# A change to a kernel

A Trainium2 kernel in raw Bass for eight cores. Each change is traced through the code before it is run; then its result is given, and at the end why.

## The inputs

From the reference program:

~~~python
kernel_name = 'mk_prb_d1_jaxref_2048_5a4065'
def setup_inputs(seed: int = 0):
    np.random.seed(seed)
    _w = jnp.asarray
    def _L0_attn_setup():
        import jax, jax.numpy as jnp
        import numpy as np
        NUM_HEADS = 16
        LN_EPS = 1e-05
        def _rope(x):
            S, D = (x.shape[-2], x.shape[-1])
            rot = D // 2
            inv_freq = 1.0 / 10000.0 ** (jnp.arange(0, rot, 2, dtype=jnp.float32) / rot)
            ang = jnp.arange(S, dtype=jnp.float32)[:, None] * inv_freq[None, :]
            ang = jnp.repeat(ang, 2, axis=-1)
            cos, sin = (jnp.cos(ang), jnp.sin(ang))
            xr, xp = (x[..., :rot], x[..., rot:])
            x1, x2 = (xr[..., 0::2], xr[..., 1::2])
            rot_half = jnp.stack((-x2, x1), axis=-1).reshape(xr.shape)
            xr = xr * cos + rot_half * sin
            return jnp.concatenate([xr, xp], axis=-1)
        key = jax.random.key(seed)
        k1, k2, k3 = jax.random.split(key, 3)
        B, S, D = (4, 2048, 2048)
        X = jax.random.normal(k1, (B, S, D), dtype=jnp.float32)
        ln_w = jnp.ones((D,), dtype=jnp.float32)
        ln_b = jnp.zeros((D,), dtype=jnp.float32)
        W_in = jax.random.normal(k2, (D, 3 * D), dtype=jnp.float32) * 0.02
        W_out = jax.random.normal(k3, (D, D), dtype=jnp.float32) * 0.02
        return {'X': X, 'ln_w': ln_w, 'ln_b': ln_b, 'W_in': W_in, 'W_out': W_out}
    _L0_attn_in = _L0_attn_setup()
    def _L0_ffn_setup():
        import jax, jax.numpy as jnp
        import numpy as np
        ZERO_POINT = 128.0
        def _dequant(wq, scale):
            return (wq.astype(jnp.float32) - ZERO_POINT) * scale[:, None]
        key = jax.random.key(seed)
        ks = jax.random.split(key, 7)
        H, I = (2048, 8192)
        B, S = (2, 2048)
        hidden_state = jax.random.normal(ks[0], (B, S, H), dtype=jnp.float32)
        gate_w = jax.random.randint(ks[1], (I, H), 0, 256, dtype=jnp.int32)
        up_w = jax.random.randint(ks[2], (I, H), 0, 256, dtype=jnp.int32)
        down_w = jax.random.randint(ks[3], (H, I), 0, 256, dtype=jnp.int32)
        gate_scale = jax.random.uniform(ks[4], (I,), dtype=jnp.float32) * 0.02
        up_scale = jax.random.uniform(ks[5], (I,), dtype=jnp.float32) * 0.02
        down_scale = jax.random.uniform(ks[6], (H,), dtype=jnp.float32) * 0.02
        return {'hidden_state': hidden_state, 'gate_w': gate_w, 'gate_scale': gate_scale, 'up_w': up_w, 'up_scale': up_scale, 'down_w': down_w, 'down_scale': down_scale}
    _L0_ffn_in = _L0_ffn_setup()
    _d = {
        "L0_attn_X": _L0_attn_in["X"],
        "L0_attn_ln_w": _L0_attn_in["ln_w"],
        "L0_attn_ln_b": _L0_attn_in["ln_b"],
        "L0_attn_W_in": _L0_attn_in["W_in"],
        "L0_attn_W_out": _L0_attn_in["W_out"],
        "L0_ffn_gate_w": _L0_ffn_in["gate_w"],
        "L0_ffn_gate_scale": _L0_ffn_in["gate_scale"],
        "L0_ffn_up_w": _L0_ffn_in["up_w"],
        "L0_ffn_up_scale": _L0_ffn_in["up_scale"],
        "L0_ffn_down_w": _L0_ffn_in["down_w"],
        "L0_ffn_down_scale": _L0_ffn_in["down_scale"],
    }
    _x0 = _d["L0_attn_X"]
    _d["L0_attn_X"] = jax.random.normal(jax.random.fold_in(jax.random.key(seed), 1), (4, 2048, 2048), dtype=_x0.dtype)
    del _x0
    return _d
~~~

## The kernel

This version passes the check below. Parts that the changes do not touch are left out, as marked.

~~~python
import math
from contextlib import ExitStack
import numpy as np
import ml_dtypes
import concourse.bass as bass
import concourse.mybir as mybir
from concourse.bass_utils import run_bass_kernel_spmd
F32 = mybir.dt.float32
BF16 = mybir.dt.bfloat16
AF = mybir.ActivationFunctionType
ALU = mybir.AluOpType
AX = mybir.AxisListType
BF = ml_dtypes.bfloat16
B, S, D, NH, DH, II = 4, 2048, 2048, 16, 128, 8192
ND = D // 128
# ... lines 16 to 19 left out
SCALE = 1.0 / math.sqrt(DH)
EPS = 1e-5
INV_D = 1.0 / D
# ... lines 23 to 30 left out
TILES = [tiles_of(p) for p in range(8)]
PLACE = [{t: i for i, t in enumerate(ts)} for ts in TILES]
TURNS = [[t for t in ts if t[0][1:] == "R"] for ts in TILES]
SQUARES = [("Q", 0, 0), ("Q", 1, 0), ("K", 0, 0), ("K", 1, 0), ("K", 0, 1), ("K", 1, 1)]
# ... lines 35 to 38 left out
def plan_of(p):
    work = []
    for i, (kind, t) in enumerate(TILES[p]):
        work += [(0.5 if kind == "V" else 1.0, ("mm", i, c)) for c in range(ND)]
        if kind[1:] == "P":
            work.append((1.0, ("turn", i // 2)))
    total, done, steps = sum(w for w, _ in work), 0.0, [[] for _ in range(64)]
    for w, item in work:
        steps[min(63, int(64 * done / total))].append(item)
        done += w
    for j in range(12):
        steps[NORM_STEP[j]].append(("norm", j))
# ... lines 51 to 58 stand in the diff
PRODUCTS = [(1, 4), (3, 0), (0, 3), (4, 2), (2, 1), (5, 5), (6, 6)]
CASTS = [[[] for _ in range(64)] for _ in range(7)]
for _g in range(7):
    for _q in range(8):
        CASTS[_g][1 + 2 * _q].append(("w", 24 * (_g + 1) + 16 + _q))
        if _g < 6:
            CASTS[_g][17 + 2 * _q].append(("w", 24 * (_g + 2) + _q))
            CASTS[_g][41 + 2 * _q].append(("w", 24 * (_g + 2) + 8 + _q))
    for _q in range(10 if _g < 6 else 4):
# ... lines 68 to 74 stand in the diff
        d = {}
        def din(name, shape, dtype):
            d[name] = nc.dram_tensor(name, shape, dtype, kind="ExternalInput").ap()
        din("xb", [S, D], F32)
# ... lines 79 to 85 left out
        din("lnwc", [128, ND], F32)
        din("lnbc", [128, ND], F32)
        din("gscp", [128, NI], F32)
        din("uscp", [128, NI], F32)
        din("dsp", [4, 128, 512], F32)
# ... lines 91 to 97 stand in the diff
        d["ctxs"] = nc.dram_tensor("ctxs", [NH, 128, 1024], BF16, kind="Internal").ap()
        self.d = d
        def at(name, shape, dtype, offset):
            return nc.alloc_sbuf_tensor_at(name, shape, dtype, offset=offset)
# ... lines 102 to 105 left out
        self.rstd = at("rstd_sb", [128, NT], F32, c + 2816)
# ... lines 107 to 109 left out
        self.lnw = at("lnw_sb", [128, ND], F32, c + 3072)
        self.lnb = at("lnb_sb", [128, ND], F32, c + 3136)
        self.pm = at("pm_sb", [128, 128], BF16, c + 3200)
        self.idf = at("idf_sb", [128, 128], F32, c + 3456)
        self.ones_f = at("ones_f", [128, 128], F32, c + 3968)
        self.bst = at("bst", [128, 4, 4, 6], F32, c + 4480)
        self.mv = at("mv", [128, NT, 2], F32, c + 4864)
        self.lnv = at("lnv", [128, NT], F32, c + 4992)
        self.sqa = at("sqa", [128, NTO], F32, c + 5120)
        self.ln2 = at("ln2", [128, NTO], F32, c + 5248)
        self.ngm = at("ngm", [128, NT], F32, c + 5312)
        self.eps2_c = at("eps2_c", [128, 1], F32, c + 5376)
        self.sc = at("sc", [128, NT], F32, c + 5440)
# ... lines 123 to 128 left out
        self.xn2 = [at(f"xn2_{k}", [128, ND * 512], BF16, a + 16384 * k) for k in range(4)]
# ... lines 130 to 140 left out
        self.rb = at("rb", [128, 512], F32, 206592)
        self.rraw = [at(f"rraw{i}", [128, 512], BF16, 208640 + 1024 * i) for i in range(2)]
        self.ra = [at(f"ra{i}", [128, 512], F32, 210688 + 2048 * i) for i in range(2)]
        self.rs = at("rs", [128, 512], F32, 214784)
# ... lines 145 to 155 stand in the diff
        self.wob = [at(f"wob{i}", [128, 8192], BF16, o) for i, o in enumerate(wob_at)]
        self.xst = [at(f"xst{i}", [128, 512], F32, (161536, 136960)[i // 4] + 2048 * (i % 4)) for i in range(8)]
        self.hres = [at(f"hres{i}", [128, 2048], BF16, a + 4096 * i) for i in range(16)]
        self.wc = [at(f"wc{i}", [128, 7168], BF16, 87808 + 14336 * i) for i in range(2)]
        self.wr = [at(f"wr{i}", [128, 4096], BF16, 116480 + 8192 * i) for i in range(2)]
        self.sg = [at(f"sg{i}", [128, 2048], F32, 132864 + 8192 * i) for i in range(2)]
        self.su = at("su", [128, 2048], F32, 149248)
        self.sd = at("sd", [128, 512], F32, 157440)
        self.scg = at("scg", [128, 512], F32, 159488)
        self.sf = at("sf", [128, 512], F32, 227072)
        self.hring = [at(f"hring{i}", [128, 2048], BF16, 161536 + 4096 * i) for i in range(2)]
# ... lines 167 to 172 stand in the diff
        self.dtmp = [at(f"dtmp{i}", [128, 512], F32, 149248 + 2048 * i) for i in range(2)]
        self.dsc = [at(f"dsc{i}", [128, 512], F32, 153344 + 2048 * i) for i in range(2)]
        self.bank = [nc.alloc_psum_tensor(f"bank{i}", [128, 512], F32) for i in range(8)]
        b = self.bank
        self.pj = b[0:2]
        self.pst = b[2:6]
# ... lines 179 to 181 left out
        self.pmi = b[7]
        self.po = b[0:4]
        sem = lambda name: st.enter_context(nc.semaphore(name))
        self.s_const = [sem(f"s_const{i}") for i in range(6)]
# ... lines 186 to 189 left out
        self.s_mv = sem("s_mv")
        self.s_aself = sem("s_aself")
        self.s_vself = sem("s_vself")
        self.s_rs = sem("s_rs")
        self.s_ng = sem("s_ng")
# ... lines 195 to 208 stand in the diff
        self.s_ws = [sem(f"s_ws{i}") for i in range(2)]
        self.s_pj = sem("s_pj")
        self.s_ev = sem("s_ev")
        self.s_tu = sem("s_tu")
# ... lines 213 to 239 left out
        self.s_xl = sem("s_xl")
        self.s_bc = sem("s_bc")
# ... lines 242 to 264 left out
    def turned(self, p, tile):
        return 6 * p + TURNS[p].index(tile) + 1
    def sync(self, e):
        d = self.d
# ... lines 269 to 301 stand in the diff
        for i, (name, dst) in enumerate([("gscp", self.gsc), ("uscp", self.usc)]):
            e.dma_start(out=dst[:, :], in_=d[name][:, :]).then_inc(self.s_const[4 + i], 16)
        for g in range(7):
            for s in range(64):
# ... lines 306 to 326 left out
                    self.move_ctx(e, 12)
        for part in PARTS[-4:]:
            self.store_part(e, part)
        self.move_ctx(e, 13)
# ... lines 331 to 341 stand in the diff
        self.load_job(e, 1)
        e.wait_ge(self.s_po, 16)
        self.load_wob(e, 3)
        for j in range(2, NJ):
# ... lines 346 to 369 left out
    def load_x(self, e, t):
        e.dma_start(out=self.xt[t][:, :], in_=self.d["xb"][t * 128:(t + 1) * 128, :]).then_inc(self.s_ldx[t], 16)
    def load_w(self, e, j):
        for q in range(8):
            self.load_wpart(e, 8 * j + q)
    def load_wpart(self, e, n):
        self.load_part(e, ("w", n))
    def load_part(self, e, part):
        i, (kind, n) = RING[part], part
# ... lines 379 to 384 left out
        src = (self.d["wip"][n // 8, :, n % 8 * 512:(n % 8 + 1) * 512] if kind == "w"
# ... lines 386 to 389 left out
        e.wait_ge(self.s_woc, n + 1)
        e.dma_start(out=self.d["wobs"][n // 16, :, n % 16 * 512:(n % 16 + 1) * 512], in_=self.wst[n % 2][:, :]
                    ).then_inc(self.s_ws[n % 2], 16)
    def load_turns(self, e, t):
# ... lines 394 to 404 stand in the diff
                    ).then_inc(self.s_cd[h % 2], 16)
    def load_ctx(self, e, h):
        e.dma_start(out=self.ctxf[:, h * 1024:(h + 1) * 1024], in_=self.d["ctxs"][h, :, :]
                    ).then_inc(self.s_cl, 16)
    def move_ctx(self, e, h):
# ... lines 410 to 418 stand in the diff
        e.dma_start(out=self.wob[fg][:, :], in_=self.d["wobs"][fg, :, :]).then_inc(self.s_wob[fg], 16)
    def load_job(self, e, j):
        if j >= 2:
            e.wait_ge(self.s_pr, j - 1)
# ... lines 423 to 434 left out
        self.attn_tensor(e)
        self.out_tensor(e)
        self.gate_tensor(e)
        self.down_tensor(e)
# ... lines 439 to 453 stand in the diff
        self.pair_tensor(e, "K", 0)
        self.pair_tensor(e, "K", 1)
        e.wait_ge(self.s_wc, 24)
        self.values_tensor(e, 0)
# ... lines 458 to 463 left out
        for c in range(ND):
            self.chunks_tensor(e, 2, (c,))
# ... lines 466 to 471 left out
        for c in range(ND):
            self.chunks_tensor(e, 3, (c,))
# ... lines 474 to 479 left out
        self.values_tensor(e, 13)
        self.norm_tensor(e, 0, 8)
        self.norm_tensor(e, 0, 9)
        self.values_tensor(e, 14)
# ... lines 484 to 519 stand in the diff
                self.proj_tensor(e, 0, PLACE[0][kind + x, t], c)
        self.turn_tensor(e, 0, TURNS[0].index((kind + "R", t)))
    def values_tensor(self, e, t, quarter=None):
        for c in range(ND) if quarter is None else range(4 * quarter, 4 * quarter + 4):
            self.proj_tensor(e, 0, PLACE[0]["V", t], c)
    def proj_tensor(self, e, p, i, c):
        kind, t = TILES[p][i]
# ... lines 527 to 529 left out
        if kind == "V":
            m = e.matmul(self.pj[n % 2][:, 0:256],
                         self.xn2[t // 4][:, c * 512 + (t % 4) * 128:c * 512 + (t % 4) * 128 + 128],
                         self.wbf[2][:, c * 256:c * 256 + 256], start=(c == 0), stop=(c == ND - 1))
        else:
            half = 128 if kind[1] == "P" else 0
            m = e.matmul(self.pj[n % 2][:, :],
                         self.wbf[0 if kind[0] == "Q" else 1][:, c * 256 + half:c * 256 + half + 128],
                         self.xn2[t][:, c * 512:c * 512 + 512], start=(c == 0), stop=(c == ND - 1))
        if c == ND - 1:
            m.then_inc(self.s_pj, 1)
    def turn_tensor(self, e, p, r):
        n = 6 * p + r
        e.wait_ge(self.s_ev, self.evicted(p, TURNS[p][r]))
        if p == 0 and r == 0:
            e.wait_ge(self.s_const[3], 16)
# ... lines 546 to 551 left out
    def norm_tensor(self, e, p, j):
        e.wait_ge(self.s_sq, 6 * p + j // 2 + 1)
        if p == 0:
            if j in (9, 11):
                e.wait_ge(self.s_ts, 6)
            if j >= 9:
# ... lines 558 to 565 stand in the diff
            else:
                e.wait_ge(self.s_nr, 12 * p + (j if j == 11 else j - 1))
        elif j in (0, 5):
            e.wait_ge(self.s_rc, 4 * (p - 1) + (1 if j == 0 else 2))
# ... lines 570 to 573 left out
    def nbank(self, p, j):
        return self.ptu if (NORM_TURN[j] if p else j in (9, 11)) else self.pmi
    def attn_tensor(self, e):
        for n in range(64 * 8):
# ... lines 578 to 589 left out
            if g < 7:
                p = g + 1
                for what in PLAN[p][s]:
# ... lines 593 to 601 left out
                    elif what[0] == "turn":
# ... lines 603 to 605 left out
            else:
                for k, h in FILL[s]:
# ... lines 608 to 624 left out
    def den_tensor(self, e, u):
# ... lines 626 to 631 left out
        elif p < 8 and u % 4 in (1, 2):
            e.wait_ge(self.s_nr, 12 * p + (4 if u % 4 == 1 else 10))
        e.matmul(self.pmi[:, :], self.ones_f[:, :], self.es[u % 2][:, :], start=True, stop=True
# ... lines 635 to 678 left out
    def gate_tensor(self, e):
        e.wait_ge(self.s_bc, 5)
        for j in range(NJ):
            e.wait_ge(self.s_pr, j + 1)
            for i, (w, b) in enumerate(PRODUCTS):
                n = 7 * j + i
                if n >= 8:
                    self.taken_tensor(e, n - 8)
                elif n < 4:
                    e.wait_ge(self.s_poe, WHOLE[28 + n])
                for c in range(8):
                    m = e.matmul(self.bank[n % 8][:, :], self.wc[j % 2][:, w * 1024 + c * 128:w * 1024 + (c + 1) * 128],
                                 self.bc[b][:, c * 512:(c + 1) * 512], start=(c == 0), stop=(c == 7))
                m.then_inc(self.s_m, 1)
    def taken_tensor(self, e, n):
        j, i = n // 7, n % 7
        if i in (0, 2, 5, 6):
            e.wait_ge(self.s_sn, 4 * j + {0: 1, 2: 2, 5: 3, 6: 4}[i])
        else:
            e.wait_ge(self.s_c, 6 * j + {1: 4, 3: 3, 4: 6}[i])
    def down_tensor(self, e):
        for k in range(32):
# ... lines 701 to 708 left out
            for tb in range(8):
                if kk == 0 and q:
                    e.wait_ge(self.s_dv, 8 * (q - 1) + tb + 1)
                elif kk == 0:
# ... lines 713 to 719 left out
                elif tb == 7:
                    m.then_inc(self.s_dk, 1)
    def inner(self, block, tb):
        p, o = block // 2, block % 2 * 1024 + tb * 128
        rows = self.hres[p] if p < 16 else self.hback[p - 16] if p < 30 else self.hring[p % 2]
        return rows[:, o:o + 128]
# ... lines 726 to 728 left out
    def vector(self, e):
        for dst, val in ((self.ones_bb, 1.0), (self.ones_f, 1.0), (self.eps_c, EPS),
                         (self.eps2_c, EPS * EPS)):
            e.memset(dst[:, :], val).then_inc(self.s_vconst, 1)
        self.first_vector(e)
        self.attn_vector(e)
        self.out_vector(e)
        self.gate_vector(e)
# ... lines 737 to 752 stand in the diff
        self.turn_vector(e, 0, 2)
        self.stats_vector(e, 11)
        self.turn_vector(e, 0, 3)
        self.norm_vector(e, 0, 0)
        self.stats_vector(e, 12)
# ... lines 758 to 765 stand in the diff
        self.norm_vector(e, 0, 4)
        self.stats_vector(e, 14)
        self.odd_vector(e, 2, (13, 15))
        self.norm_vector(e, 0, 5)
        self.stats_vector(e, 15)
        self.turn_vector(e, 0, 4)
        self.norm_vector(e, 0, 6)
        self.odd_vector(e, 3, (1, 3))
        self.norm_vector(e, 0, 7)
        self.odd_vector(e, 3, (5, 7, 9, 11, 13, 15))
# ... lines 776 to 779 left out
    def stats_vector(self, e, t):
        e.wait_ge(self.s_ldx[t], 16)
        if t >= 4:
            e.wait_ge(self.s_mv, t - 3)
        for q in range(4):
            m = e.bn_stats(self.bst[:, t % 4, q, :], self.xt[t][:, q * 512:(q + 1) * 512])
        m.then_inc(self.s_bs, 1)
        e.wait_ge(self.s_bs, t + 1)
# ... lines 788 to 815 stand in the diff
        e.wait_ge(self.s_tu, n + 1)
        if n:
            e.wait_ge(self.s_ro, n)
# ... lines 819 to 821 left out
        dst, size = (self.q2[p % 2], 1024) if kind[0] == "Q" else (self.k2[p % 2], 2048)
        e.wait_ge(self.s_ta, n + 1)
        e.wait_ge(self.s_ts, n + 1)
        for h in range(2):
            m = e.tensor_add(dst[64 * h:64 * h + 64, h * size + t * 512:h * size + t * 512 + 512],
                             self.ra[n % 2][64 * h:64 * h + 64, :], self.rs[64 * h:64 * h + 64, :])
        m.then_inc(self.s_ro, 1)
    def norm_vector(self, e, p, j):
        kind, h, half = SQUARES[j // 2]
        o = (0 if kind == "Q" else 2 + 2 * half) + j % 2
        e.wait_ge(self.s_nm, 12 * p + j + 1)
        e.reduce_max(self.mx[:, h, o:o + 1], self.nbank(p, j)[:, :], axis=AX.X).then_inc(self.s_nr, 1)
    def bound_vector(self, e, p):
# ... lines 835 to 842 left out
        e.tensor_scalar(self.biasc[p % 2][:, :], self.qm[:, :], -0.5 * SCALE, None, ALU.mult).then_inc(self.s_bi, 1)
# ... lines 844 to 883 left out
    def scale_vector(self, e, u):
# ... lines 885 to 888 left out
        e.reciprocal(self.rb[:, :], self.pmi[:, :]).then_inc(self.s_rc, 1)
        e.wait_ge(self.s_rc, u + 1)
        e.wait_ge(self.s_av, 16 * u + 16)
        if g < 7:
            if g >= 2:
                e.wait_ge(self.s_cd[h % 2], 16 * (g - 1))
            dst, o = self.ctx[g % 2], h % 2 * 1024 + qg * 512
        else:
            dst, o = self.ctxf, h * 1024 + qg * 512
        e.tensor_mul(dst[:, o:o + 512], self.pcx[u % 2][:, :], self.rb[:, :]).then_inc(self.s_cx, 1)
    def out_vector(self, e):
# ... lines 900 to 909 left out
        e.tensor_scalar(self.r1p[:, 0:NTO], self.rstd[:, 0:NTO], 1.0, None, ALU.add)
        e.tensor_mul(self.nmr[:, 0:NTO], self.ngm[:, 0:NTO], self.rstd[:, 0:NTO]).then_inc(self.s_r1p, 1)
        e.wait_ge(self.s_po, 24)
        self.prep_first(e, 0)
        self.prep_second(e, 0)
    def rows_of_products(self, e, lo, hi):
        e.wait_ge(self.s_xl, 64)
        x1t, x2u, x1u, x2t = self.bc[0], self.bc[1], self.x1u, self.x2t
        for dst, one, two, op in ((2, x1t, x2u, ALU.add), (3, x1u, x2u, ALU.subtract), (4, x2t, x1t, ALU.subtract),
                                  (5, x1t, x1u, ALU.add), (6, x2t, x2u, ALU.add))[lo:hi]:
            e.tensor_tensor(self.bc[dst][:, :], one[:, :], two[:, :], op).then_inc(self.s_bc, 1)
    def prep_first(self, e, j):
        wr, wc = self.wr[j % 2], self.wc[j % 2]
        e.wait_ge(self.s_lw[j % 2], 16 * (j // 2 + 1))
        if 2 <= j <= NJ + 1:
            e.wait_ge(self.s_m, 7 * (j - 1))
        elif j > NJ and (j - NJ) % 8 == 1:
            e.wait_ge(self.s_dt, j - NJ - 1)
        elif j > NJ:
# ... lines 929 to 942 left out
    def gate_vector(self, e):
        for j in range(NJ):
            p = j // 2
            b, a, x = (self.bank[(7 * j + i) % 8] for i in (1, 3, 4))
            dst = self.su if j % 2 else self.sg[p % 2]
            c1t, c1u, c2t, c2u = (dst[:, 512 * i:512 * i + 512] for i in range(4))
# ... lines 949 to 987 left out
    def rest_vector(self, e, n):
        tb, x = n % 8, self.xl[n % 3]
        e.wait_ge(self.s_lx[n % 3], 16 * (n // 3 + 1))
        self.vmark(e.tensor_scalar(x[:, :], x[:, :], self.r1p[:, tb:tb + 1], self.nmr[:, tb:tb + 1], ALU.mult, ALU.add))
# ... lines 992 to 994 left out
    def amark(self, inst):
        inst.then_inc(self.s_aself, 1)
        self.na += 1
# ... lines 998 to 1002 left out
        self.down_scalar(e)
    def first_scalar(self, e):
        e.wait_ge(self.s_vconst, 4)
# ... lines 1006 to 1037 stand in the diff
        self.made_scalar(e, "V", 2)
        self.square_scalar(e, 0, 1)
        self.made_scalar(e, "V", 3)
        self.chunks_scalar(e, 2, (0, 2))
        self.made_scalar(e, "V", 4)
# ... lines 1043 to 1059 stand in the diff
        self.made_scalar(e, "KR", 3)
        self.made_scalar(e, "KP", 3)
        self.square_scalar(e, 0, 4)
        self.made_scalar(e, "V", 12)
        self.made_scalar(e, "V", 13)
# ... lines 1065 to 1078 stand in the diff
        e.activation(self.xt[t][:, 0:size], self.xt[t][:, 0:size], AF.Identity, bias=self.nm[:, t:t + 1],
                     scale=self.sc[:, t:t + 1]).then_inc(self.s_xha, 1)
    def dev_scalar(self, e, k):
        lo, hi = 4 * k, 4 * k + 4
        self.amark(e.activation(self.ln2[:, lo:hi], self.mv[:, lo:hi, 1], AF.Ln, bias=self.eps_c[:, :]))
# ... lines 1084 to 1094 stand in the diff
            e.wait_ge(self.s_tr, n + 1)
            e.activation(self.xn2[k][:, c * 512:(c + 1) * 512], self.pst[n % 4][:, :], AF.Identity,
                         bias=self.lnb[:, c:c + 1], scale=self.lnw[:, c:c + 1]).then_inc(self.s_te, 1)
    def made_scalar(self, e, kind, t):
        self.evict_scalar(e, 0, PLACE[0][kind, t])
    def evict_scalar(self, e, p, i):
        kind, t = TILES[p][i]
# ... lines 1102 to 1104 left out
        if kind == "V":
            if p >= 2:
                e.wait_ge(self.s_av, 64 * (p - 1))
            e.activation(self.v2[p % 2][:, t * 256:(t + 1) * 256], src[:, 0:256], AF.Copy).then_inc(self.s_ev, 1)
        elif kind[1] == "R":
            r = 6 * p + TURNS[p].index((kind, t))
# ... lines 1111 to 1113 left out
            e.activation(self.rraw[r % 2][:, :], src[:, :], AF.Copy).then_inc(self.s_ev, 1)
        else:
            dst, size = (self.q2[p % 2], 1024) if kind[0] == "Q" else (self.k2[p % 2], 2048)
            e.activation(dst[0:64, size + t * 512:size + t * 512 + 512], src[0:64, :], AF.Copy)
            e.activation(dst[64:128, t * 512:t * 512 + 512], src[64:128, :], AF.Copy).then_inc(self.s_ev, 1)
    def square_scalar(self, e, p, j):
        kind, h, half = SQUARES[j]
        if 6 * p + j:
            e.wait_ge(self.s_nm, 12 * p + 2 * j)
        e.wait_ge(self.s_ro, self.turned(p, (kind + "R", 2 * half + 1)))
        e.wait_ge(self.s_ev, self.evicted(p, (kind + "P", 2 * half + 1)))
        if kind == "Q":
# ... lines 1126 to 1129 left out
    def attn_scalar(self, e):
        for n in range(64 * 8):
# ... lines 1132 to 1140 left out
            e.activation(self.ebig[:, kb * 512:kb * 512 + 512], self.psc[n % 2][:, :], AF.Exp,
                         bias=self.biasc[g % 2][:, hh:hh + 1], scale=SCALE).then_inc(self.s_ex, 1)
            if g < 7:
                for what in PLAN[g + 1][s]:
                    if what[0] == "mm" and what[2] == ND - 1:
# ... lines 1146 to 1148 left out
            else:
                for k, h in FILL[s]:
                    if h == 13:
                        e.wait_ge(self.s_pf, k + 1)
                        e.activation(self.early[k][:, :], self.po[k % 2][:, :], AF.Copy).then_inc(self.s_pp, 1)
    def out_scalar(self, e):
        for i in range(32):
            t, fg = LATE[i] % NTO, LATE[i] // NTO
            dst = self.d["accs"][t * 128:(t + 1) * 128, fg * 512:(fg + 1) * 512]
            if fg == 0:
                e.wait_ge(self.s_poa, BEGUN[i])
                e.dma_start(out=dst, in_=self.early[t][:, :]).then_inc(self.s_ae, 16)
            else:
# ... lines 1162 to 1165 left out
                e.activation(self.xst[n % 8][:, :], self.po[i % 4][:, :], AF.Copy).then_inc(self.s_poe, 1)
                e.wait_ge(self.s_poe, n + 1)
                e.dma_start(out=dst, in_=self.xst[n % 8][:, :]).then_inc(self.s_as[n % 8], 16)
    def gate_scalar(self, e):
# ... lines 1170 to 1172 left out
        for r in range(2):
            e.wait_ge(self.s_const[4 + r], 16)
        for j in range(NJ):
# ... lines 1176 to 1181 left out
            e.activation(self.sd[:, :], d[:, :], AF.Copy).then_inc(self.s_sn, 1)
# ... lines 1183 to 1187 left out
            e.activation(self.scg[:, :], c[:, :], AF.Copy).then_inc(self.s_sn, 1)
# ... lines 1189 to 1193 left out
            e.activation(self.sf[:, :], f[:, :], AF.Copy).then_inc(self.s_sn, 1)
            e.wait_ge(self.s_m, 7 * j + 7)
            e.activation(self.scg[:, :], g[:, :], AF.Copy).then_inc(self.s_sn, 1)
        self.finish_scalar(e, NJ - 1, 3)
        self.finish_scalar(e, NJ - 1, 0)
    def finish_scalar(self, e, j, t):
        p, up = j // 2, j % 2
        dst = (self.su if up else self.sg[p % 2])[:, t * 512:(t + 1) * 512]
# ... lines 1202 to 1205 left out
        scale = (self.usc if up else self.gsc)[:, 2 * p + t // 2:2 * p + t // 2 + 1]
        e.activation(dst, dst, AF.Identity if up else AF.Silu, scale=scale).then_inc(self.s_f, 1)
# ... lines 1208 to 1230 left out
    def store_out(self, e, n):
        t, fg = n % 8, n // 8
        e.wait_ge(self.s_do, n + 1)
        e.dma_start(out=self.d["out"][t * 128:(t + 1) * 128, fg * 512:(fg + 1) * 512], in_=self.accl[t][:, :]
# ... lines 1235 to 1251 stand in the diff
        self.cast_pool(e, 3)
        self.turn_pool(e, 0, 5)
        self.cast_pool(e, 4)
        for g in range(7):
            p = g + 1
            for s in range(64):
                for what in PLAN[p][s]:
                    if what[0] == "turn":
                        self.turn_pool(e, p, what[1])
                for part in CASTS[g][s]:
                    self.cast_part(e, part)
        for j in range(NJ):
            p = j // 2
            dst = self.su if j % 2 else self.sg[p % 2]
            c1t, c2u = dst[:, 0:512], dst[:, 1536:2048]
# ... lines 1267 to 1282 left out
    def cast_pool(self, e, j):
        for q in range(8):
            self.cast_part(e, ("w", 8 * j + q))
    def cast_part(self, e, part):
        i, (kind, n) = RING[part], part
        e.wait_ge(self.s_wl[i % 4], 16 * (i // 4 + 1))
        if kind == "o":
            if n >= 2:
                e.wait_ge(self.s_ws[n % 2], 16 * (n // 2))
            e.tensor_copy(self.wst[n % 2][:, :], self.wf32[i % 4][:, :]).then_inc(self.s_woc, 1)
            return
        p, w, q = n // 24, n // 8 % 3, n % 8
        if q == 0 and p:
# ... lines 1296 to 1305 stand in the diff
        e.wait_ge(self.s_ev, self.evicted(p, (kind, t)))
        if p == 0:
            e.wait_ge(self.s_cs[t], 32)
        if n >= 2:
            e.wait_ge(self.s_ro, n - 1)
        e.tensor_mul(self.ra[n % 2][:, :], self.rraw[n % 2][:, :], self.cos[:, t * 512:(t + 1) * 512]
                     ).then_inc(self.s_ta, 1)
# ... lines 1313 to 1323 left out
def host_prep(inputs):
# ... lines 1325 to 1337 left out
    for g in range(8):
        for w, base in enumerate((0, 2048, 4096)):
# ... lines 1340 to 1357 left out
    shared = dict(
        wip=wip, wop=wop, gbp=gbp, ubp=ubp, dwp=dwp,
        lnwc=np.ascontiguousarray(ln_w.reshape(ND, 128).T),
        lnbc=np.ascontiguousarray(ln_b.reshape(ND, 128).T),
# ... lines 1362 to 1364 left out
        idf=np.eye(128, dtype=np.float32),
# ... lines 1366 to 1374 left out
    for c in range(8):
# ... lines 1376 to 1385 left out
        in_maps.append(m)
    return in_maps
def kernel(**inputs):
# ... lines 1389 to 1391 left out
    Y = np.empty((B, S, D), np.float32)
# ... lines 1393 to 1397 left out
~~~

## The check

Each version is built for the chip and then run in the instruction-level simulator with its race detector on. The run must end, and the outputs must be finite and agree with the reference within bounds. A version can fail by a data race, a semaphore race, a deadlock, NaN or inf, wrong values, a read of memory that it has not written, or a refusal by the build. The simulator fills memory that was never written with NaN and refuses most reads of bytes that still belong to an earlier tile.

## Change 1, to the kernel above

~~~diff
--- before.py
+++ after.py
@@ -51,8 +51,10 @@
     return steps
 PLAN = [None] + [plan_of(p) for p in range(1, 8)]
 FILL = [[] for _ in range(64)]
-for _i in range(8 * 14):
-    FILL[5 + _i * 58 // (8 * 14)].append((_i // 14, _i % 14))
+_ORDER = ([(_k, _h) for _k in (0, 1) for _h in range(12)] + [(_k, _h) for _k in (0, 1) for _h in (12, 13)]
+          + [(_k, _h) for _k in range(2, 8) for _h in range(14)])
+for _i, _item in enumerate(_ORDER):
+    FILL[2 + _i * 61 // len(_ORDER)].append(_item)
 LATE = [8, 9, 10, 11, 0, 12, 1, 2, 13, 3, 4, 14, 5, 6, 15, 7] + list(range(16, 32))
 WHOLE = [sum(_t >= 8 for _t in LATE[:_i + 1]) for _i in range(32)]
 BEGUN = [_i + 1 - WHOLE[_i] for _i in range(32)]
@@ -68,7 +70,8 @@
         CASTS[_g][44 + 2 * _q].append(("o", 10 * _g + _q))
 PARTS = [("w", _n) for _n in range(40)] + [_part for _steps in CASTS for _step in _steps for _part in _step]
 RING = {_part: _i for _i, _part in enumerate(PARTS)}
-BATCHES = [(0, 1), (1, 2), (2, 3), (3, 4), (4, 6), (6, 8), (8, 10), (10, 12), (12, 14), (14, 16)]
+ROWS = [2, 3, 4, 0, 1, 5, 6, 7]
+NORMALISED = [(1, 0), (2, 0), (3, 0), (4, 1), (0, 2), (0, 3), (5, 0), (6, 4)]
 class Program:
     def __init__(self, nc, st):
         self.nc = nc
@@ -91,7 +94,7 @@
         din("pmat", [128, 128], BF16)
         din("idf", [128, 128], F32)
         d["out"] = nc.dram_tensor("out", [NTO * 128, D], F32, kind="ExternalOutput").ap()
-        d["xns"] = nc.dram_tensor("xns", [128, ND, 1024], BF16, kind="Internal").ap()
+        d["xns"] = nc.dram_tensor("xns", [1024, D], BF16, kind="Internal").ap()
         d["accs"] = nc.dram_tensor("accs", [NTO * 128, D], F32, kind="Internal").ap()
         d["wobs"] = nc.dram_tensor("wobs", [4, 128, 8192], BF16, kind="Internal").ap()
         d["hs"] = nc.dram_tensor("hs", [14, 128, 2048], BF16, kind="Internal").ap()
@@ -145,11 +148,9 @@
         self.sqb = at("sqb", [128, 1024], BF16, 216832)
         self.ctx = [at(f"ctx{i}", [128, 2 * 1024], BF16, 218880 + 4096 * i) for i in range(2)]
         xt_at = [a + 32768, a + 40960, a + 49152, a + 57344, 177920, 186112, 194304, 112384,
-                 a + 49152, a + 57344, 177920, 186112, 194304, 112384, 136960, 218880]
+                 136960, a + 49152, a + 57344, 177920, 186112, 194304, 112384, 218880]
         self.xt = [at(f"xt{t}", [128, D], F32, o) for t, o in enumerate(xt_at)]
-        self.xnst = [at("xnst0", [128, 8, 512], BF16, 136960), at("xnst1", [128, 8, 512], BF16, 218880)]
-        self.bt = [at(f"bt{i}", [128, 128], F32, 202496 + 512 * i) for i in range(4)]
-        self.ri = at("ri", [128, 512], F32, 206592)
+        self.y = [at(f"y{i}", [128, D], BF16, o) for i, o in enumerate((124672, 202496, 218880, 222976))]
         self.ctxf = at("ctxf", [128, NH * 1024], BF16, a)
         self.early = [at(f"early{i}", [128, 512], F32, a + 32768 + 2048 * i) for i in range(8)]
         wob_at = [145152, a + 49152, 87808, 145152]
@@ -167,6 +168,8 @@
         self.bc = [at(f"bc{i}", [128, 4096], BF16, 169728 + 8192 * k) for i, k in enumerate((0, 6, 2, 3, 4, 5, 1))]
         self.x1u = at("x1u", [128, 4096], BF16, 104192)
         self.x2t = at("x2t", [128, 4096], BF16, 128768)
+        self.rows_in = {(f, t): at(f"rows{f}{t}", [128, 8, 512], BF16, o)
+                        for f, t, o in ((0, 0, 169728), (1, 1, 218880), (0, 1, 104192), (1, 0, 128768))}
         self.hback = [at(f"hback{i}", [128, 2048], BF16, 169728 + 4096 * i) for i in range(14)]
         self.accl = [at(f"accl{i}", [128, 512], F32, 132864 + 2048 * i) for i in range(8)]
         self.xl = [at(f"xl{i}", [128, 512], F32, o) for i, o in enumerate((157440, 159488, 227072))]
@@ -195,14 +198,11 @@
         self.s_sc = sem("s_sc")
         self.s_xha = sem("s_xha")
         self.s_xhp = sem("s_xhp")
-        self.s_bt = sem("s_bt")
-        self.s_bT = sem("s_bT")
-        self.s_ri = sem("s_ri")
+        self.s_y = sem("s_y")
         self.s_tr = sem("s_tr")
         self.s_te = sem("s_te")
         self.s_td = sem("s_td")
-        self.s_tn = sem("s_tn")
-        self.s_xd = [sem(f"s_xd{i}") for i in range(2)]
+        self.s_yd = [sem(f"s_yd{i}") for i in range(4)]
         self.s_wl = [sem(f"s_wl{i}") for i in range(4)]
         self.s_wc = sem("s_wc")
         self.s_woc = sem("s_woc")
@@ -269,33 +269,44 @@
         self.load_x(e, 0)
         for i, (name, dst) in enumerate([("lnwc", self.lnw), ("lnbc", self.lnb), ("idf", self.idf)]):
             e.dma_start(out=dst[:, :], in_=d[name][:, :]).then_inc(self.s_const[i], 16)
-        for t in (1, 2, 3):
+        for t in (1, 2, 3, 4):
+            self.load_x(e, t)
+        for q in range(4):
+            self.load_wpart(e, q)
+        self.load_x(e, 5)
+        for q in range(4, 8):
+            self.load_wpart(e, q)
+        for t in (6, 7):
             self.load_x(e, t)
         self.load_turns(e, 0)
         e.dma_start(out=self.pm[:, :], in_=d["pmat"][:, :]).then_inc(self.s_const[3], 16)
-        for q in range(4):
-            self.load_wpart(e, q)
-        self.load_x(e, 4)
-        for q in range(4, 8):
-            self.load_wpart(e, q)
-        for t in (5, 6, 7):
-            self.load_x(e, t)
-        self.spill_x(e, 0)
-        for t in (8, 9):
-            self.load_x(e, t)
         self.load_w(e, 1)
         self.load_turns(e, 1)
-        self.load_w(e, 2)
+        self.load_x(e, 8)
+        e.wait_ge(self.s_tr, 16)
+        e.wait_ge(self.s_y, 2)
+        self.load_x(e, 9)
+        for q in range(16, 20):
+            self.load_wpart(e, q)
+        self.load_x(e, 10)
         e.wait_ge(self.s_tr, 32)
-        for t in (10, 11):
+        e.wait_ge(self.s_y, 3)
+        self.load_x(e, 11)
+        for n in (0, 1):
+            self.store_y(e, n)
+        for q in range(20, 24):
+            self.load_wpart(e, q)
+        for n in (2, 3):
+            self.store_y(e, n)
+        for t in (12, 13, 14):
+            e.wait_ge(self.s_y, t - 6)
             self.load_x(e, t)
-        self.spill_x(e, 1)
-        for t in (12, 13):
-            self.load_x(e, t)
+        for n in range(4, 8):
+            self.store_y(e, n)
+        for q in (2, 3):
+            e.wait_ge(self.s_yd[q], 32)
+        self.load_x(e, 15)
         self.load_turns(e, 2)
-        for q in range(2):
-            e.wait_ge(self.s_xd[q], 32)
-            self.load_x(e, 14 + q)
         self.load_turns(e, 3)
         self.load_w(e, 3)
         self.load_w(e, 4)
@@ -331,11 +342,13 @@
         e.wait_ge(self.s_pj, 28 * 8)
         self.load_wob(e, 1)
         e.wait_ge(self.s_av, 64 * 7)
-        self.load_rows(e, self.bc[0], 0, 0)
-        self.load_rows(e, self.x1u, 0, 1)
-        self.load_rows(e, self.x2t, 1, 0)
+        for q in range(4):
+            e.wait_ge(self.s_yd[q], 32)
+        self.load_rows(e, 0, 0)
+        self.load_rows(e, 0, 1)
+        self.load_rows(e, 1, 0)
         e.wait_ge(self.s_cl2, 32)
-        self.load_rows(e, self.bc[1], 1, 1)
+        self.load_rows(e, 1, 1)
         e.wait_ge(self.s_cx, 32)
         self.load_job(e, 0)
         e.wait_ge(self.s_bc, 5)
@@ -394,11 +407,10 @@
         for name, dst in (("cosp", self.cos), ("sinp", self.sin)):
             e.dma_start(out=dst[:, t * 512:(t + 1) * 512], in_=self.d[name][:, t * 512:(t + 1) * 512]
                         ).then_inc(self.s_cs[t], 16)
-    def spill_x(self, e, k):
-        for q in range(2):
-            e.wait_ge(self.s_tn, 16 * k + 8 * q + 8)
-            e.dma_start(out=self.d["xns"][:, 8 * q:8 * q + 8, k * 512:(k + 1) * 512], in_=self.xnst[q][:, :, :]
-                        ).then_inc(self.s_xd[q], 16)
+    def store_y(self, e, n):
+        t = ROWS[n]
+        e.wait_ge(self.s_y, n + 1)
+        e.dma_start(out=self.d["xns"][t * 128:(t + 1) * 128, :], in_=self.y[n % 4][:, :]).then_inc(self.s_yd[n % 4], 16)
     def spill_ctx(self, e, h):
         e.wait_ge(self.s_cx, 2 * h + 2)
         e.dma_start(out=self.d["ctxs"][h, :, :], in_=self.ctx[h // 2 % 2][:, (h % 2) * 1024:(h % 2 + 1) * 1024]
@@ -410,9 +422,10 @@
         e.wait_ge(self.s_cx, 2 * h + 2)
         e.dma_start(out=self.ctxf[:, h * 1024:(h + 1) * 1024],
                     in_=self.ctx[h // 2 % 2][:, (h % 2) * 1024:(h % 2 + 1) * 1024]).then_inc(self.s_cl2, 16)
-    def load_rows(self, e, dst, f, t):
-        e.dma_start(out=dst[:, :], in_=self.d["xns"][:, 8 * f:8 * f + 8, t * 512:(t + 1) * 512]
-                    ).then_inc(self.s_xl, 16)
+    def load_rows(self, e, f, t):
+        e.dma_start_transpose(out=self.rows_in[f, t][:, :, :],
+                              in_=self.d["xns"][t * 512:(t + 1) * 512, f * 1024:(f + 1) * 1024]
+                              ).then_inc(self.s_xl, 16)
     def load_wob(self, e, fg):
         for q in range(2):
             e.wait_ge(self.s_ws[q], 16 * 8 * (fg + 1))
@@ -439,15 +452,11 @@
     def first_tensor(self, e):
         e.wait_ge(self.s_const[2], 16)
         e.wait_ge(self.s_vconst, 4)
-        self.chunks_tensor(e, 0, range(4))
-        self.bt_tensor(e, 0)
-        self.chunks_tensor(e, 0, range(4, ND))
+        self.chunks_tensor(e, 0, range(ND))
         self.ready_tensor(e, 0)
         e.wait_ge(self.s_wc, 8)
         self.pair_tensor(e, "Q", 0)
-        self.chunks_tensor(e, 1, range(4))
-        self.bt_tensor(e, 1)
-        self.chunks_tensor(e, 1, range(4, ND))
+        self.chunks_tensor(e, 1, range(ND))
         self.ready_tensor(e, 1)
         self.pair_tensor(e, "Q", 1)
         e.wait_ge(self.s_wc, 16)
@@ -484,36 +493,21 @@
         self.norm_tensor(e, 0, 10)
         self.norm_tensor(e, 0, 11)
         self.values_tensor(e, 15)
-    def bt_tensor(self, e, k):
-        e.wait_ge(self.s_bt, 4 * k + 4)
-        if k:
-            e.wait_ge(self.s_ri, k)
-        for i in range(4):
-            m = e.transpose(self.pmi[:, i * 128:(i + 1) * 128], self.bt[i][:, :], self.idf[:, :])
-        m.then_inc(self.s_bT, 1)
     def chunks_tensor(self, e, k, cs):
         if cs[0] == 0:
             e.wait_ge(self.s_xha, 4 + 2 * k)
-            e.wait_ge(self.s_xhp, 1 + 2 * k)
+            e.wait_ge(self.s_xhp, 2 * k + 2 if k else 1)
         for c in cs:
             n = 16 * k + c
             if n >= 4:
-                b = n - 4
-                if b < 32:
-                    e.wait_ge(self.s_te, b + 1)
-                    e.wait_ge(self.s_tn, b + 1)
-                elif b % 2 == 0:
-                    e.wait_ge(self.s_te, 32 + (b - 32) // 2 + 1)
-                else:
-                    e.wait_ge(self.s_td, (b - 32) // 2 + 1)
+                e.wait_ge(self.s_td if n % 2 else self.s_te, (n - 4) // 2 + 1)
             for i in range(4):
                 m = e.transpose(self.pst[n % 4][:, i * 128:(i + 1) * 128],
                                 self.xt[4 * k + i][:, c * 128:(c + 1) * 128], self.idf[:, :])
             m.then_inc(self.s_tr, 1)
     def ready_tensor(self, e, k):
-        e.wait_ge(self.s_te, 16 * (k + 1) if k < 2 else 32 + 8 * (k - 1))
-        if k >= 2:
-            e.wait_ge(self.s_td, 8 * (k - 1))
+        e.wait_ge(self.s_te, 8 * (k + 1))
+        e.wait_ge(self.s_td, 8 * (k + 1))
     def pair_tensor(self, e, kind, t):
         for x in "RP":
             for c in range(ND):
@@ -558,8 +552,6 @@
                 e.wait_ge(self.s_nr, j - 1)
             elif j:
                 e.wait_ge(self.s_nr, j)
-            else:
-                e.wait_ge(self.s_ri, 2)
         elif NORM_TURN[j]:
             if j == 4:
                 e.wait_ge(self.s_ts, 6 * p + 6)
@@ -737,16 +729,19 @@
         self.down_vector(e)
     def first_vector(self, e):
         e.wait_ge(self.s_vconst, 4)
-        for t in range(4):
+        for t in range(5):
             self.stats_vector(e, t)
-        self.bt_vector(e, 0)
-        self.rows_vector(e, 0)
-        for t in (4, 5, 6, 7):
-            self.stats_vector(e, t)
+        e.wait_ge(self.s_const[0], 16)
+        e.wait_ge(self.s_const[1], 16)
+        self.odd_vector(e, 0, (1, 3))
+        self.stats_vector(e, 5)
+        self.odd_vector(e, 0, (5, 7, 9, 11, 13, 15))
+        self.stats_vector(e, 6)
+        self.stats_vector(e, 7)
         self.turn_vector(e, 0, 0)
-        self.bt_vector(e, 1)
-        self.rows_vector(e, 1)
+        self.odd_vector(e, 1, (1, 3, 5, 7))
         self.stats_vector(e, 8)
+        self.odd_vector(e, 1, (9, 11, 13, 15))
         self.stats_vector(e, 9)
         self.turn_vector(e, 0, 1)
         self.stats_vector(e, 10)
@@ -758,8 +753,6 @@
         self.norm_vector(e, 0, 1)
         self.stats_vector(e, 13)
         self.norm_vector(e, 0, 2)
-        e.wait_ge(self.s_const[0], 16)
-        e.wait_ge(self.s_const[1], 16)
         self.odd_vector(e, 2, (1, 3))
         self.norm_vector(e, 0, 3)
         self.odd_vector(e, 2, (5, 7, 9, 11))
@@ -788,28 +781,12 @@
         e.bn_aggr(self.mv[:, t, :], self.bst[:, t % 4, :, :]).then_inc(self.s_mv, 1)
         e.wait_ge(self.s_mv, t + 1)
         e.tensor_scalar(self.ngm[:, t:t + 1], self.mv[:, t, 0:1], -1.0, None, ALU.mult).then_inc(self.s_ng, 1)
-    def bt_vector(self, e, k):
-        e.wait_ge(self.s_rs, k + 1)
-        if k:
-            e.wait_ge(self.s_bT, k)
-        for t in range(4 * k, 4 * k + 4):
-            e.tensor_scalar(self.bt[t % 4][:, :], self.ones_f[:, :], self.rstd[:, t:t + 1], self.sqa[:, t:t + 1],
-                            ALU.mult, ALU.mult).then_inc(self.s_bt, 1)
     def odd_vector(self, e, k, cs):
         for c in cs:
             n = 16 * k + c
             e.wait_ge(self.s_tr, n + 1)
             e.tensor_scalar(self.xn2[k][:, c * 512:(c + 1) * 512], self.pst[n % 4][:, :], self.lnw[:, c:c + 1],
                             self.lnb[:, c:c + 1], ALU.mult, ALU.add).then_inc(self.s_td, 1)
-    def rows_vector(self, e, k):
-        e.wait_ge(self.s_ri, k + 1)
-        for c in range(ND):
-            n = 16 * k + c
-            if k and c % 8 == 0:
-                e.wait_ge(self.s_xd[c // 8], 16)
-            e.wait_ge(self.s_te, n + 1)
-            e.tensor_mul(self.xnst[c // 8][:, c % 8, :], self.pst[n % 4][:, :], self.ri[:, :]
-                         ).then_inc(self.s_tn, 1)
     def turn_vector(self, e, p, r):
         kind, t = TURNS[p][r]
         n = 6 * p + r
@@ -1006,32 +983,34 @@
         for t in range(4):
             self.scale_scalar(e, t)
             self.row_scalar(e, t, 2048 if t < 3 else 1024)
-        self.dev_scalar(e, 0)
         e.wait_ge(self.s_const[0], 16)
         e.wait_ge(self.s_const[1], 16)
-        self.chunks_scalar(e, 0, range(4))
-        self.ri_scalar(e, 0)
-        self.chunks_scalar(e, 0, range(4, ND))
+        self.chunks_scalar(e, 0, (0, 2, 4))
+        self.scale_scalar(e, 4)
+        self.chunks_scalar(e, 0, (6, 8, 10))
+        self.scale_scalar(e, 5)
+        self.chunks_scalar(e, 0, (12, 14))
+        self.scale_scalar(e, 6)
+        self.row_scalar(e, 6, 2048)
         self.made_scalar(e, "QR", 0)
+        self.scale_scalar(e, 7)
+        self.row_scalar(e, 7, 1024)
         self.made_scalar(e, "QP", 0)
-        self.scale_scalar(e, 4)
-        self.row_scalar(e, 4, 2048)
-        self.scale_scalar(e, 5)
-        self.row_scalar(e, 6, 2048)
+        self.dev_scalar(e, 0)
+        self.chunks_scalar(e, 1, range(0, ND, 2))
         self.dev_scalar(e, 1)
-        self.chunks_scalar(e, 1, range(4))
-        self.ri_scalar(e, 1)
-        self.chunks_scalar(e, 1, range(4, ND))
+        self.scale_scalar(e, 8)
+        self.row_scalar(e, 8, 2048)
         self.made_scalar(e, "QR", 1)
         self.made_scalar(e, "QP", 1)
+        self.scale_scalar(e, 9)
         self.made_scalar(e, "KR", 0)
         self.made_scalar(e, "KP", 0)
-        self.scale_scalar(e, 6)
-        self.row_scalar(e, 8, 2048)
+        self.scale_scalar(e, 10)
+        self.row_scalar(e, 10, 2048)
         self.made_scalar(e, "KR", 1)
         self.made_scalar(e, "KP", 1)
-        self.scale_scalar(e, 7)
-        self.row_scalar(e, 10, 2048)
+        self.scale_scalar(e, 11)
         self.square_scalar(e, 0, 0)
         self.made_scalar(e, "V", 0)
         self.made_scalar(e, "V", 1)
@@ -1043,17 +1022,19 @@
         self.chunks_scalar(e, 2, (4, 6))
         self.made_scalar(e, "V", 5)
         self.square_scalar(e, 0, 2)
-        self.scale_scalar(e, 8)
+        self.scale_scalar(e, 12)
         self.row_scalar(e, 12, 2048)
+        self.scale_scalar(e, 13)
         self.chunks_scalar(e, 2, (8, 10))
         self.made_scalar(e, "V", 6)
         self.chunks_scalar(e, 2, (12, 14))
         self.made_scalar(e, "V", 7)
         self.square_scalar(e, 0, 3)
         self.made_scalar(e, "KR", 2)
-        self.scale_scalar(e, 9)
+        self.scale_scalar(e, 14)
         self.row_scalar(e, 14, 2048)
         self.made_scalar(e, "KP", 2)
+        self.scale_scalar(e, 15)
         for q in range(4):
             self.chunks_scalar(e, 3, (4 * q, 4 * q + 2))
             self.made_scalar(e, "V", 8 + q)
@@ -1065,14 +1046,14 @@
         self.square_scalar(e, 0, 5)
         self.made_scalar(e, "V", 14)
         self.made_scalar(e, "V", 15)
-    def scale_scalar(self, e, b):
-        lo, hi = BATCHES[b]
-        e.wait_ge(self.s_mv, hi)
-        self.amark(e.activation(self.lnv[:, lo:hi], self.mv[:, lo:hi, 1], AF.Ln, bias=self.eps2_c[:, :], scale=1.0 + EPS))
+    def scale_scalar(self, e, t):
+        e.wait_ge(self.s_mv, t + 1)
+        self.amark(e.activation(self.lnv[:, t:t + 1], self.mv[:, t:t + 1, 1], AF.Ln, bias=self.eps2_c[:, :],
+                                scale=1.0 + EPS))
         e.wait_ge(self.s_aself, self.na)
-        e.activation(self.sc[:, lo:hi], self.lnv[:, lo:hi], AF.Exp, scale=-0.5).then_inc(self.s_sc, 1)
+        e.activation(self.sc[:, t:t + 1], self.lnv[:, t:t + 1], AF.Exp, scale=-0.5).then_inc(self.s_sc, 1)
     def row_scalar(self, e, t, size):
-        e.wait_ge(self.s_sc, t + 1 if t < 4 else 3 + t // 2)
+        e.wait_ge(self.s_sc, t + 1)
         e.wait_ge(self.s_ng, t + 1)
         self.amark(e.activation(self.nm[:, t:t + 1], self.sc[:, t:t + 1], AF.Identity, scale=self.ngm[:, t:t + 1]))
         e.wait_ge(self.s_aself, self.na)
@@ -1084,11 +1065,6 @@
         e.activation(self.sqa[:, lo:hi], self.lnv[:, lo:hi], AF.Exp, scale=0.5)
         e.wait_ge(self.s_aself, self.na)
         e.activation(self.rstd[:, lo:hi], self.ln2[:, lo:hi], AF.Exp, scale=-0.5).then_inc(self.s_rs, 1)
-    def ri_scalar(self, e, k):
-        e.wait_ge(self.s_bT, k + 1)
-        if k:
-            e.wait_ge(self.s_tn, 16 * k)
-        e.activation(self.ri[:, :], self.pmi[:, :], AF.Copy).then_inc(self.s_ri, 1)
     def chunks_scalar(self, e, k, cs):
         for c in cs:
             n = 16 * k + c
@@ -1235,17 +1211,28 @@
                     ).then_inc(self.s_st[t], 16)
     def gpsimd(self, e):
         self.row_pool(e, 3, 1024)
-        self.cast_pool(e, 0)
+        for q in range(4):
+            self.cast_part(e, ("w", q))
+        self.row_pool(e, 4, 0)
+        for q in range(4, 8):
+            self.cast_part(e, ("w", q))
         self.row_pool(e, 5, 0)
-        self.row_pool(e, 7, 0)
+        self.row_pool(e, 7, 1024)
         self.turn_pool(e, 0, 0)
         self.cast_pool(e, 1)
-        self.cast_pool(e, 2)
+        for n in range(4):
+            self.y_pool(e, n)
         self.turn_pool(e, 0, 1)
+        for q in range(16, 20):
+            self.cast_part(e, ("w", q))
+        self.row_pool(e, 9, 0)
         self.turn_pool(e, 0, 2)
-        self.row_pool(e, 9, 0)
+        for q in range(20, 24):
+            self.cast_part(e, ("w", q))
+        self.turn_pool(e, 0, 3)
         self.row_pool(e, 11, 0)
-        self.turn_pool(e, 0, 3)
+        for n in range(4, 8):
+            self.y_pool(e, n)
         self.row_pool(e, 13, 0)
         self.turn_pool(e, 0, 4)
         self.row_pool(e, 15, 0)
@@ -1296,10 +1283,22 @@
             e.wait_ge(self.s_pj, self.evicted(p - 1, (("QP", 1), ("KP", 3), ("V", 15))[w]))
         e.tensor_copy(self.wbf[w][:, q * 512:(q + 1) * 512], self.wf32[i % 4][:, :]).then_inc(self.s_wc, 1)
     def row_pool(self, e, t, first):
-        e.wait_ge(self.s_sc, t + 1 if t < 4 else 3 + t // 2)
+        e.wait_ge(self.s_sc, t + 1)
         e.wait_ge(self.s_ng, t + 1)
         e.tensor_scalar(self.xt[t][:, first:], self.xt[t][:, first:], self.ngm[:, t:t + 1], self.sc[:, t:t + 1],
                         ALU.add, ALU.mult).then_inc(self.s_xhp, 1)
+    def y_pool(self, e, n):
+        t = ROWS[n]
+        e.wait_ge(self.s_rs, t // 4 + 1)
+        by_scalar, by_pool = NORMALISED[t]
+        if by_scalar:
+            e.wait_ge(self.s_xha, by_scalar)
+        if by_pool:
+            e.wait_ge(self.s_xhp, by_pool)
+        if n >= 4:
+            e.wait_ge(self.s_yd[n % 4], 16)
+        e.tensor_scalar(self.y[n % 4][:, :], self.xt[t][:, :], self.rstd[:, t:t + 1], self.sqa[:, t:t + 1],
+                        ALU.mult, ALU.mult).then_inc(self.s_y, 1)
     def turn_pool(self, e, p, r):
         kind, t = TURNS[p][r]
         n = 6 * p + r
~~~

### Trace

1. Hunks in order.
- FILL: new `_ORDER`, spread over steps from 2.
- BATCHES is replaced by ROWS and NORMALISED.
- `xns` becomes [1024, D].
- `xt_at` moves tiles 8 to 14. `xnst`, `bt`, `ri` go and four `y` buffers come. `rows_in` aliases bc[0], bc[1], x1u, x2t.
- Semaphores: s_bt, s_bT, s_ri, s_tn, s_xd go; s_y and s_yd[4] come.
- sync: new load order, `store_y`, and `load_rows` by `dma_start_transpose`.
- tensor: `bt_tensor` goes, `chunks_tensor` waits are uniform, and norm 0 loses the s_ri wait.
- vector: odd chunks for k=0,1. scalar: even chunks, `scale_scalar` per tile. gpsimd: `y_pool`, new row split.

2. FILL. The count is 24+4+84 = 112. Item 0 is at step 2, item 24 (k=0, h=12) at 2+24*61//112 = 15 (formerly 11), item 111 at 62. Each k still meets h=0 first and h=13 last. k=0 and k=1 interleave, but `self.po[k % 2]` puts them in banks 0 and 1, so one group's first matmul cannot clear the other's bits (the Trainium skill's PSUM page makes that per bank). k=2 starts after k=0 and k=1 are both finished. The waits inside the FILL loop of `attn_tensor` are left out. Heads 12 and 13 come later than before, heads 0 to 11 three steps earlier at the start.

3. Does the normalisation count fit? ACT rows in order: 0,1,2,3,6,7,8,10,12,14, so s_xha is 4 after row 3, 6 after row 7, 8 after row 10, 10 after row 14. Pool rows: 3,4,5,7,9,11,13,15, so s_xhp is 1, 4 after row 7, 6 after row 11, 8 after row 15. `4 + 2*k` and `2*k+2 if k else 1` ask 4/1, 6/4, 8/6, 10/8. Exact. Tiles 3 and 7 are split at 1024 on both sides. NORMALISED: t=3 (4,1), t=4 (0,2), t=5 (0,3), t=6 (5,0), t=7 (6,4) all match.

4. Transpose banks. Chunk n waits for n-4 in s_te (even) or s_td (odd), value (n-4)//2+1. n=4: s_te 1; n=17: s_td 7, the seventh odd chunk, 13; n=63: s_td 30, chunk 59. Even chunks are all on ACT and odd all on DVE, in rising order, so counts and banks agree. `ready_tensor` asks 8(k+1) of each. lnw and lnb are awaited by both engines before k=0.

5. Reuse of tile memory. xn2 steps by 16384 from a.
- Tile 9 takes tile 2's place and tile 10 tile 3's: ROWS gives n=0 and n=1, closed by `wait_ge(self.s_y, 2)` and s_tr 16.
- Tile 11 takes tile 4's: n=2, s_y 3 and s_tr 32.
- Tiles 12, 13, 14 take those of 5, 6, 7 (n=5,6,7): s_y 6, 7, 8.
- Tile 15 lies over y2 and y3: s_yd[2] and [3] at 32, both stores of each.

6. Can xn2[2] overwrite tiles 0 and 1 before `y_pool` reads them? Chunks 0 to 7 cover tile 0 (n=3), and the transposes need s_xhp 6, which is row 11 on Pool after y_pool(3). Chunks 8 to 15 cover tile 1 (n=4), which Pool reads after row 11, so that argument does not serve. ACT writes chunk 8 after `scale_scalar(e, 12)`, needing s_mv 13, hence the load of tile 12, hence s_y 6. DVE writes chunk 9 after `stats_vector(e, 13)`, hence s_y 7. Both include n=4. xn2[3] covers tiles 9 and 10, whose transposes are finished by s_tr 49, and neither has a y row.

7. Cycles. Pool's row 4 sits before casts 4 to 7; it needs scale 4, which needs stats 4, loaded before the weights. Row 7 needs scale 7, after QR 0, which needs eight casts: done earlier. y_pool(0) needs s_rs 1, dev_scalar(0) after QP 0. y_pool(2) needs s_rs 2, after chunks of k=1, which need s_xhp 4, before it on Pool. Tile 9 needs s_y 2. Weight part 16 needs cast 12, in `cast_pool(e, 1)`; part 20 needs cast 16, after turn 1, which needs QR 1 and `load_turns(e, 1)`, issued earlier. Scale 11 follows KP 1; row 11 and then y 4 and 5 release load 12. Scale 15 waits for tile 15, which waits for stores 6 and 7, whose `y_pool` calls precede row 13. No ring.

8. Values and layout. Formerly xnst was the transposed tile times rstd*sqa; now y is the same product per row, in bf16, with no lnw in either. rows (f,t) are xns rows 512t.. and columns 1024f.., 1024 columns onto 8 blocks of 128 partitions by 512. Addresses: (0,0) at bc[0], (1,1) at 218880 = 169728+6*8192 = bc[1], (0,1) x1u, (1,0) x2t, as the products use them. Each is 4096 bf16 per partition. The element is 2 bytes, the destination SBUF and the issuer SP, an HWDGE engine, as the Trainium skill's DMA page requires. All four are on one queue, so there is one transposing stream. s_xl still reaches 64. How the builder maps a three-dimensional destination, the Trainium skill does not say; blocks-of-128 order is the natural reading.

9. Are the DRAM rows complete before they are read? `for q in range(4): e.wait_ge(self.s_yd[q], 32)` stands before the first `load_rows`, and each s_yd receives two increments of 16.

10. Who reuses y0 (124672 to 128768) and y1 (202496 to 206592)? Stores 4 and 5 read them, and s_yd[0], s_yd[1] at 32 are awaited only in step 9. Printed overlays: wr[1] at 124672, loaded after it; bc and hback over 202496, written after s_xl. Attention buffers at those addresses are left out. If one lies there, one order is that stores 6 and 7 follow on the same queue and are awaited; by the Trainium skill's DMA page a completed later descriptor shows an earlier one has finished reading, per engine, and all these stores have 128 partitions. That is an order for the hardware, but a detector may not count it. It stays an open risk.

11. Operands. `y_pool` is SBUF to SBUF on Pool with two float32 [128,1] scalars; no PSUM. pmi's first norm use no longer has a predecessor in bt, so the dropped s_ri wait has no object.

12. Weighing: counts, reuse and cycles close on printed lines. The riskiest access is the reuse of y0 and y1 after stores 4 and 5, closed for the printed overlays by the four s_yd waits; next comes the transposing load. The forecast is a pass, with a data race as the main alternative.

Verdict before the run: it passes the check (chance of passing: 57 in 100).

### Result

The version read memory that it had not written, or went out of bounds.

~~~text
RuntimeError: Attempt to read data for sbuf tensor bc0_172 (id: 135) accessed memory that's potentially conflicting with
  - rows00_181 (line 104, 
~~~

## Trying a fix

The message, cut after "(line 104,", refuses a read through `bc0_172` because its bytes are held by `rows00_181`. The change allocates `rows_in` as four new tensors over `bc[0]`, `bc[1]`, `x1u` and `x2t`. `load_rows` now writes through those names, as `rows00` does at 169728. Once `s_xl` reaches 64, `rows_of_products` reads `self.bc[0]`, and `gate_tensor` reads `self.bc[b]`; neither name was written. Equal addresses and a met semaphore do not pass the bytes back to the earlier tensor. The `rows_in` allocation set this off. A repair must write and read under one name. The same slip stands for `bc[1]`, `x1u` and `x2t`. Mending the destination covers all four and leaves every reader as it is: the dictionary holds the old tensors, viewed as eight blocks of 512.

~~~diff
--- before.py
+++ after.py
@@ -169,6 +169,5 @@
         self.x1u = at("x1u", [128, 4096], BF16, 104192)
         self.x2t = at("x2t", [128, 4096], BF16, 128768)
-        self.rows_in = {(f, t): at(f"rows{f}{t}", [128, 8, 512], BF16, o)
-                        for f, t, o in ((0, 0, 169728), (1, 1, 218880), (0, 1, 104192), (1, 0, 128768))}
+        self.rows_in = {(0, 0): self.bc[0], (1, 1): self.bc[1], (0, 1): self.x1u, (1, 0): self.x2t}
         self.hback = [at(f"hback{i}", [128, 2048], BF16, 169728 + 4096 * i) for i in range(14)]
         self.accl = [at(f"accl{i}", [128, 512], F32, 132864 + 2048 * i) for i in range(8)]
@@ -424,5 +423,5 @@
                     in_=self.ctx[h // 2 % 2][:, (h % 2) * 1024:(h % 2 + 1) * 1024]).then_inc(self.s_cl2, 16)
     def load_rows(self, e, f, t):
-        e.dma_start_transpose(out=self.rows_in[f, t][:, :, :],
+        e.dma_start_transpose(out=self.rows_in[f, t][:, :].rearrange("p (c s) -> p c s", c=8),
                               in_=self.d["xns"][t * 512:(t + 1) * 512, f * 1024:(f + 1) * 1024]
                               ).then_inc(self.s_xl, 16)
~~~

All four loads now write the tensors that the products and the gate matmuls read, so the refusal has no second name left. Addresses, bytes, queue and the 64 counts of `s_xl` are unchanged. The new risk is small: the builder must take a rearranged view with the same steps as the old three-dimensional tensor. Faults that the refusal may have hidden weigh more: the block order of the transpose, and the reuse of `y0` and `y1`. A pass is likelier than not. Chance of passing: 77 in 100.

The patched version passed the check.

The run confirms that one written name satisfies the check, and that the view's block order gives right values; it was not run on a chip. It only quiets the check: addresses, transfers and waits stay as in change 1, with no order added and nothing given up. Renaming the reads in `rows_of_products` and `gate_tensor` is another place to mend, but that was not run. In the cause, "neither name was written" is too wide: `rows_of_products` writes `bc[2]` to `bc[6]` by name.

## Why change 1 failed

The deciding rule stands in the stated check: most reads of bytes that still belong to an earlier tile are refused. It concerns ownership, not values or order. Before the change the destination passed to `load_rows` was the tensor that the products read.

On a chip the same bytes would be read, ordered by `e.wait_ge(self.s_xl, 64)`, so only the checker objects.

The trace in hindsight. Step 8 went wrong. It checked "(0,0) at bc[0], (1,1) at 218880 = 169728+6*8192 = bc[1], (0,1) x1u, (1,0) x2t, as the products use them", and took equal addresses as proof that the products may read the data. It never asked under which name the bytes were written, though step 1 had noted that `rows_in` aliases the four buffers. The printed lines of `load_rows` and `rows_of_products` sufficed. Its reading of the transposed block order did hold: the patched version gives values within bounds.

The numbers recounted in steps 2 to 6 hold, but one sentence of step 2 does not: "Heads 12 and 13 come later than before" is true for k=0 only (step 11 to 15). For k=1 they move from step 18 to step 16, and for k=2 head 12 moves from 25 to 23. This had no part in the failure.

Step 10's open risk about `y0` and `y1` remains in the patched version, whose edits do not touch those lines, and no race was reported there. Step 12 ranked it first, and it was not the fault. The transposing load, ranked next, carried the fault in the name of its destination, not in its block order, and step 12's forecast of a pass was wrong.

To carry over. When a change writes bytes through a second tensor over the same addresses, check that each later read of those bytes uses the name that last wrote them. Equal addresses and a correct semaphore wait do not satisfy this simulator.
